# A change to a kernel

A Trainium2 kernel in Tile for eight cores. Each change is traced through the code before it is run; then its result is given, and at the end why.

## The inputs

From the reference program:

~~~python
kernel_name = 'mk_adj_preln_d1_adj_r2_1bc152'
_drawn_inputs = setup_float32
def setup_float32(seed: int=0):
    np.random.seed(seed)
    _w = jnp.asarray
    def _rec_inputs():
        import jax
        import jax.numpy as jnp
        _gk = jax.random.key(0)
        x = -0.0002928 + 1 * jax.random.normal(jax.random.fold_in(_gk, 1), (4096, 256), jnp.float32)
        _w = (1.0 + jnp.arange(4096, dtype=jnp.float32)) ** (-0.5)
        _w = _w / _w.mean()
        _pij = jnp.clip(0.00195312 * _w[:, None] * _w[None, :], 0.0, 1.0)
        _a = jax.random.uniform(jax.random.fold_in(_gk, 2), (4096, 4096)) < _pij
        _a = jnp.logical_or(_a, jnp.swapaxes(_a, -1, -2))
        _a = jnp.logical_or(_a, jnp.eye(4096, dtype=bool))
        _af = _a.astype(jnp.float32)
        _af = _af * jax.random.uniform(jax.random.fold_in(_gk, 3), (4096, 4096), jnp.float32, 0.05, 5.41998)
        adj = _af
        return (x, adj)
    x, adj = _rec_inputs()
    def _L0_gnn_setup():
        import jax, jax.numpy as jnp
        import numpy as np
        N = 4096
        D = 256
        key = jax.random.key(0)
        ks = jax.random.split(key, 6)
        s = 1.0 / np.sqrt(D)
        return {'x': jax.random.normal(ks[0], (N, D), jnp.float32), 'spatial_encoding': jax.random.normal(ks[1], (N, N), jnp.float32), 'edge_encoding': jax.random.normal(ks[2], (N, N), jnp.float32), 'Wq': jax.random.normal(ks[3], (D, D), jnp.float32) * s, 'bq': jnp.zeros((D,), jnp.float32), 'Wk': jax.random.normal(ks[4], (D, D), jnp.float32) * s, 'bk': jnp.zeros((D,), jnp.float32), 'Wv': jax.random.normal(ks[5], (D, D), jnp.float32) * s, 'bv': jnp.zeros((D,), jnp.float32)}
    _L0_gnn_all = _L0_gnn_setup()
    _L0_gnn_in = {k: v for k, v in _L0_gnn_all.items() if k in ('Wq', 'bq', 'Wk', 'bk', 'Wv', 'bv')}
    del _L0_gnn_all
    return {'x': x, 'adj': adj, 'L0_gnn_Wq': _L0_gnn_in['Wq'], 'L0_gnn_bq': _L0_gnn_in['bq'], 'L0_gnn_Wk': _L0_gnn_in['Wk'], 'L0_gnn_bk': _L0_gnn_in['bk'], 'L0_gnn_Wv': _L0_gnn_in['Wv'], 'L0_gnn_bv': _L0_gnn_in['bv']}
def setup_float32(seed=0):
    import zlib
    import numpy as np
    out = dict(_drawn_inputs(seed))
    spreads = {'L0_gnn_bq': (0.0, 0.71), 'L0_gnn_bk': (0.0, 0.8), 'L0_gnn_bv': (0.0, 0.1)}
    factors = {}
    for name, (base, spread) in spreads.items():
        noise = np.random.default_rng([zlib.crc32(name.encode()), seed]).standard_normal(out[name].shape)
        drawn = base * np.exp(spread * noise) if base else spread * noise
        out[name] = jnp.asarray(drawn.astype(out[name].dtype))
    for name, factor in factors.items():
        out[name] = (out[name] * factor).astype(out[name].dtype)
    return out
def setup_inputs():
    return {k: jnp.asarray(v).astype(jnp.bfloat16) for k, v in setup_float32(0).items()}
~~~

## The kernel

This version passes the check below.

~~~python
import concourse.bass as bass
from concourse import mybir
from concourse.masks import make_identity
F32 = mybir.dt.float32
BF16 = mybir.dt.bfloat16
U32 = mybir.dt.uint32
ALU = mybir.AluOpType
ACTF = mybir.ActivationFunctionType
AX = mybir.AxisListType
ENG = mybir.EngineType
GROUPS = [list(range(8))]
def input_shard_spec():
    return {}
def kernel(tc, ins, outs):
    nc = tc.nc
    x, adj = ins["x"], ins["adj"]
    Wq, bq, Wk = ins["L0_gnn_Wq"], ins["L0_gnn_bq"], ins["L0_gnn_Wk"]
    Wv, bv = ins["L0_gnn_Wv"], ins["L0_gnn_bv"]
    out = outs[0]
    pid_sp = nc.sync.partition_id()
    pid_act = nc.scalar.partition_id()
    def after(one, other):
        tc.add_manual_dep(
            one.ins, other.ins.name,
            mybir.DependencyInfo(mybir.DependencyClass.Sync, mybir.DependencyReason.DATA), reason="dma order",
        )
    with (
        tc.tile_pool(name="const", bufs=1) as cp,
        tc.tile_pool(name="work", bufs=3) as wp,
        tc.tile_pool(name="psS", bufs=3, space=bass.MemoryType.PSUM) as psS,
        tc.tile_pool(name="psO", bufs=1, space=bass.MemoryType.PSUM) as psO,
        tc.tile_pool(name="psM", bufs=1, space=bass.MemoryType.PSUM) as psM,
        tc.manual_schedule(engines={ENG.PE, ENG.Activation, ENG.DVE, ENG.SP}),
    ):
        def big(name):
            return psS.tile([128, 1024], F32, name=name, tag="s")
        def small(name, shape=(128, 4), dt=F32):
            return psM.tile(list(shape), dt, name=name, tag="m")
        xq = cp.tile([128, 2, 2, 256], BF16, name="xq")
        xv = x[:, :].rearrange("(a r b i p) d -> b a i r (p d)", a=4, r=8, b=2, i=32, p=2)
        for b in range(2):
            eng, pid = (nc.sync, pid_sp) if b == 0 else (nc.scalar, pid_act)
            eng.dma_start(
                out=xq[:, b].rearrange("q p d -> q (p d)"),
                in_=xv[b][:, :, bass.ds(pid, 1), :].rearrange("a i r e -> a i (r e)"),
            )
        wq_sb = cp.tile([128, 2, 256], BF16, name="wq_sb")
        wk_sb = cp.tile([128, 2, 256], BF16, name="wk_sb")
        wv_sb = cp.tile([128, 2, 256], BF16, name="wv_sb")
        brow = cp.tile([1, 256], BF16, name="brow")
        bvb = cp.tile([128, 256], BF16, name="bvb")
        nc.sync.dma_start(out=wq_sb[:], in_=Wq[:, :].rearrange("(h p) d -> p h d", p=128))
        nc.sync.dma_start(out=wk_sb[:], in_=Wk[:, :].rearrange("(h p) d -> p h d", p=128))
        nc.sync.dma_start(out=brow[:], in_=bq[:].rearrange("(o d) -> o d", o=1))
        nc.sync.dma_start(out=wv_sb[:], in_=Wv[:, :].rearrange("(h p) d -> p h d", p=128))
        eps = cp.tile([128, 1], F32, name="eps")
        nc.vector.memset(eps[:], 1e-5)
        ones = cp.tile([1, 8], BF16, name="ones")
        nc.vector.memset(ones[:], 1.0)
        junk = cp.tile([128, 2], F32, name="junk")
        nc.scalar.activation(out=junk[:, 0:1], in_=eps[:], func=ACTF.Sqrt)
        zeros = cp.tile([128, 512], BF16, name="zeros")
        nc.vector.memset(zeros[:], 0.0)
        warm = psO.tile([128, 512], F32, name="warm", tag="O")
        def keep_busy(n, cols=512):
            for _ in range(n):
                nc.tensor.matmul(warm[:, 0:cols], lhsT=zeros[:, 0:128], rhs=zeros[:, 0:cols], start=True, stop=True)
        keep_busy(9)
        ident = cp.tile([128, 128], BF16, name="ident")
        make_identity(nc, ident[:])
        identf = cp.tile([128, 128], F32, name="identf")
        make_identity(nc, identf[:])
        m2i = cp.tile([4, 4], F32, name="m2i")
        nc.gpsimd.tensor_scalar(out=m2i[:], in0=identf[0:4, 0:4], scalar1=-2.0, scalar2=None, op0=ALU.mult)
        V_own = cp.tile([128, 4, 257], BF16, name="V_own")
        nc.gpsimd.memset(V_own[:, :, 256:257], 1.0)
        adj_sb = [cp.tile([128, 4, 1024], BF16, name=f"adj{m}") for m in range(4)]
        av = adj[:, :].rearrange("(m r t j) (a k) -> m t a j r k", m=4, r=8, t=4, j=32, a=4)
        def load_adj(m, t):
            return nc.sync.dma_start(
                out=adj_sb[m][:, t, :],
                in_=av[m, t][:, :, bass.ds(pid_sp, 1), :].rearrange("a j r k -> a j (r k)"),
            )
        for t in range(2):
            load_adj(0, t)
        xr = cp.tile([128, 4, 256], BF16, name="xr")
        A = cp.tile([128, 2, 256], BF16, name="A")
        aps = big("aps")
        for mh in range(2):
            for kh in range(2):
                nc.tensor.matmul(
                    aps[:, 256 * mh : 256 * mh + 256], lhsT=wq_sb[:, kh, 128 * mh : 128 * mh + 128],
                    rhs=wk_sb[:, kh, :], start=(kh == 0), stop=(kh == 1),
                )
        hT_own = cp.tile([128, 2, 2, 128, 2], BF16, name="hT_own")
        sts, mvs, sds, rss, hns = [], [], [], [], []
        for b in range(2):
            sts.append(wp.tile([128, 2, 6], F32, name="st", tag="st", bufs=2))
            mvs.append(wp.tile([128, 2, 2], F32, name="mv", tag="mv", bufs=2))
            sds.append(wp.tile([128, 2], F32, name="sd", tag="sd", bufs=2))
            rss.append(wp.tile([128, 2], F32, name="rs", tag="rs", bufs=2))
            hns.append(wp.tile([128, 2, 256], BF16, name="hn", tag="hn", bufs=2))
        def ln_stats(b, p):
            nc.vector.bn_stats(out=sts[b][:, p, :], in_=xq[:, b, p, :])
        def ln_std(b):
            for p in range(2):
                nc.vector.bn_aggr(out=mvs[b][:, p, :], in_=sts[b][:, p, :])
            nc.scalar.activation(out=sds[b][:], in_=mvs[b][:, :, 1], func=ACTF.Sqrt, bias=eps[:], scale=1.0)
        def ln_scale(b):
            nc.vector.reciprocal(out=rss[b][:], in_=sds[b][:])
            for p in range(2):
                nc.vector.tensor_scalar(
                    out=hns[b][:, p, :], in0=xq[:, b, p, :], scalar1=mvs[b][:, p, 0:1], scalar2=rss[b][:, p : p + 1],
                    op0=ALU.subtract, op1=ALU.mult,
                )
        def ln_flip(b, p):
            hps = psS.tile([128, 2, 128], BF16, name="hps", tag="s")
            for dh in range(2):
                nc.tensor.transpose(hps[:, dh, :], hns[b][:, p, 128 * dh : 128 * dh + 128], ident[:])
            return nc.scalar.activation(out=hT_own[:, b, :, :, p], in_=hps[:], func=ACTF.Relu)
        bps = small("bps")
        for h in range(2):
            nc.tensor.matmul(
                bps[:, h : h + 1], lhsT=brow[:, 128 * h : 128 * h + 128], rhs=ones[:, 0:1], start=True, stop=True
            )
        bqc = cp.tile([128, 2], BF16, name="bqc")
        bp = cp.tile([128, 2], F32, name="bp")
        ln_stats(0, 0)
        ln_stats(0, 1)
        ln_std(0)
        ln_stats(1, 0)
        ln_scale(0)
        ln_flip(0, 0)
        ln_flip(0, 1)
        ln_stats(1, 1)
        ln_std(1)
        nc.scalar.copy(out=A[:].rearrange("d h e -> d (h e)"), in_=aps[:, 0:512])
        ln_scale(1)
        keep_busy(4)
        ln_flip(1, 0)
        last_relu = ln_flip(1, 1)
        nc.scalar.activation(out=junk[:, 1:2], in_=sds[1][:, 0:1], func=ACTF.Exp)
        nc.vector.tensor_copy(out=bqc[:], in_=bps[:, 0:2])
        bps2 = small("bps2")
        for eh in range(2):
            for kh in range(2):
                nc.tensor.matmul(
                    bps2[:, eh : eh + 1], lhsT=wk_sb[:, kh, 128 * eh : 128 * eh + 128], rhs=bqc[:, kh : kh + 1],
                    start=(kh == 0), stop=(kh == 1),
                )
        nc.vector.tensor_copy(out=bp[:], in_=bps2[:, 0:2])
        qp = cp.tile([128, 2, 2, 128, 2], BF16, name="qp")
        def q_proj(b):
            qps = big("qps")
            for eh in range(2):
                for dh in range(2):
                    nc.tensor.matmul(
                        qps[:, 256 * eh : 256 * eh + 256], lhsT=A[:, dh, 128 * eh : 128 * eh + 128],
                        rhs=hT_own[:, b, dh].rearrange("d c p -> d (c p)"), start=(dh == 0), stop=(dh == 1),
                    )
            for eh in range(2):
                nc.vector.tensor_scalar(
                    out=qp[:, eh, b].rearrange("e c p -> e (c p)"), in0=qps[:, 256 * eh : 256 * eh + 256],
                    scalar1=bp[:, eh : eh + 1], scalar2=1.0 / 32.0, op0=ALU.add, op1=ALU.mult,
                )
        keep_busy(1)
        q_proj(0)
        wvT = cp.tile([128, 2, 256], BF16, name="wvT")
        wps = small("wps", (128, 2, 256), BF16)
        for vh in range(2):
            for dh in range(2):
                nc.tensor.transpose(
                    wps[:, dh, 128 * vh : 128 * vh + 128], wv_sb[:, vh, 128 * dh : 128 * dh + 128], ident[:]
                )
        nc.scalar.copy(out=wvT[:], in_=wps[:])
        q_proj(1)
        keep_busy(6)
        def v_proj(b):
            vps = psO.tile([128, 512], F32, name="vps", tag="O")
            for p in range(2):
                for dh in range(2):
                    nc.tensor.matmul(
                        vps[:, 256 * p : 256 * p + 256], lhsT=hT_own[:, b, dh, :, p], rhs=wvT[:, dh, :],
                        start=(dh == 0), stop=(dh == 1),
                    )
            nc.scalar.copy(
                out=V_own[:, 2 * b : 2 * b + 2, 0:256], in_=vps[:].rearrange("q (p v) -> q p v", p=2)
            )
        hT = cp.tile([128, 8, 2, 2, 4, 64], BF16, name="hT")
        V = cp.tile([128, 8, 4, 257], BF16, name="V")
        xb = cp.tile([128, 4, 256], F32, name="xb")
        Stile, mxs, Sbs, PTs, Os, nms, sums = {}, {}, {}, {}, {}, {}, {}
        def open_tile(m, t):
            if (m, t) not in Stile:
                Stile[m, t] = big("S")
                Sbs[m, t] = wp.tile([128, 1024], F32, name="sb", tag="sb", bufs=9)
            if m not in mxs:
                mxs[m] = wp.tile([128, 3, 4], F32, name="mx", tag="mx")
            return Stile[m, t]
        def qk_bank(m, t, bank, rhs):
            S = open_tile(m, t)
            c0 = 32 * m + 16 * (t % 2)
            for dh in range(2):
                for a in range(4):
                    nc.tensor.matmul(
                        S[32 * a : 32 * a + 32, 512 * bank : 512 * bank + 512],
                        lhsT=qp[:, dh, t // 2, c0 : c0 + 16, :].rearrange("e c p -> e (c p)"), rhs=rhs(dh, a),
                        start=(dh == 0), stop=(dh == 1), tile_position=(0, 32 * a),
                    )
        def qk_half(m, t, b):
            qk_bank(m, t, b, lambda dh, a: hT[:, :, b, dh, a, :])
        def add_half(m, t, b):
            nc.vector.tensor_tensor_reduce(
                out=Sbs[m, t][:].rearrange("q (r b c) -> q r b c", r=8, b=2)[:, :, b, :],
                in0=Stile[m, t][:, 512 * b : 512 * b + 512].rearrange("q (r c) -> q r c", r=8),
                in1=adj_sb[m][:, t, :].rearrange("q (r b c) -> q r b c", r=8, b=2)[:, :, b, :],
                scale=1.0, scalar=-3.0e38, op0=ALU.add, op1=ALU.max, accum_out=mxs[m][:, 1 + b, t : t + 1],
            )
        def join_halves(m):
            nc.vector.tensor_tensor(out=mxs[m][:, 0, :], in0=mxs[m][:, 1, :], in1=mxs[m][:, 2, :], op=ALU.max)
        def qk(m, t):
            for h in range(2):
                qk_bank(m, t, h, lambda dh, a: hT[:, 4 * h : 4 * h + 4, :, dh, a, :])
        def add(m, t):
            nc.vector.tensor_tensor_reduce(
                out=Sbs[m, t][:], in0=Stile[m, t][:], in1=adj_sb[m][:, t, :],
                scale=1.0, scalar=-3.0e38, op0=ALU.add, op1=ALU.max, accum_out=mxs[m][:, 0, t : t + 1],
            )
        def mx_flip(m, t0=0, t1=4):
            n = t1 - t0
            mps = small("mps", (4, 128))
            nc.tensor.transpose(mps[0:n], mxs[m][:, 0, t0:t1], identf[:])
            mr = wp.tile([4, 4, 32], F32, name="mr", tag="mr")
            mr1 = wp.tile([4, 32], F32, name="mr1", tag="mr1")
            nc.vector.tensor_reduce(
                out=mr1[0:n], in_=mps[0:n].rearrange("t (a j) -> t j a", a=4), axis=AX.X, op=ALU.max
            )
            nc.vector.tensor_copy(out=mr[0:n], in_=mr1[0:n].unsqueeze(1).to_broadcast([n, 4, 32]))
            sums[m, t0] = mr
        def mx_back(m, t0=0, t1=4):
            n = t1 - t0
            nps = small("nps")
            nc.tensor.matmul(
                nps[:, 0:n], lhsT=sums[m, t0][0:n].rearrange("t a j -> t (a j)"), rhs=m2i[0:n, 0:n],
                start=True, stop=True,
            )
            nm = wp.tile([128, 4], F32, name="nm", tag="nm")
            nc.scalar.copy(out=nm[:, 0:n], in_=nps[:, 0:n])
            if m not in PTs:
                PTs[m] = cp.tile([128, 16, 4, 32], U32, name=f"PT{m}")
            for t in range(t0, t1):
                P = wp.tile([128, 1024], BF16, name="P", tag="P", bufs=5)
                Ps[m, t] = P
                nc.scalar.activation(
                    out=P[:], in_=Sbs[m, t][:], func=ACTF.Exp, bias=nm[:, t - t0 : t - t0 + 1], scale=2.0
                )
        Ps = {}
        def flip(m, t):
            nc.vector.transpose(
                out=PTs[m][:, :, t, :], in_=Ps[m, t][:].bitcast(U32).rearrange("q (b i) -> q b i", i=32)
            )
        def values(m, ks, c0=0, c1=257):
            PTb = PTs[m][:].bitcast(BF16).rearrange("k b t (j p) -> k b (t j) p", p=2)
            if m not in Os and c0 == 0:
                Os[m] = psO.tile([128, 512], F32, name="O", tag="O")
            O = Os.get(m)
            if c0 == 128:
                Os["high"] = small("high", (128, 129))
                O = Os["high"]
            for k in ks:
                b, r, p = k // 16, (k // 2) % 8, k % 2
                nc.tensor.matmul(
                    O[:, 0 : c1 - c0], lhsT=PTb[:, 2 * r + b, :, p], rhs=V[:, r, 2 * b + p, c0:c1],
                    start=(k == 0), stop=(k == 31),
                )
        every = cp.tile([128, 4, 8, 256], BF16, name="every")
        ob = cp.tile([128, 4, 256], BF16, name="ob")
        ri = cp.tile([128, 4], F32, name="ri")
        def norm(m, c0=0, c1=256):
            O = Os["high"] if c0 else Os[m]
            if c1 == 256:
                nc.vector.reciprocal(out=ri[:, m : m + 1], in_=(O[:, 128:129] if c0 else O[:, 256:257]))
            nc.vector.scalar_tensor_tensor(
                out=ob[:, m, c0:c1], in0=O[:, 0 : c1 - c0], scalar=ri[:, m : m + 1], in1=xb[:, m, c0:c1],
                op0=ALU.mult, op1=ALU.add,
            )
        def norm_aside(m):
            nc.vector.reciprocal(out=ri[:, m : m + 1], in_=Os[m][:, 256:257])
            ot = wp.tile([128, 256], F32, name="ot", tag="ot", bufs=2)
            nc.scalar.activation(out=ot[:], in_=Os[m][:, 0:256], func=ACTF.Copy, scale=ri[:, m : m + 1])
            nc.gpsimd.tensor_tensor(out=ob[:, m, :], in0=ot[:], in1=xb[:, m, :], op=ALU.add)
        with tc.collective(replica_groups=GROUPS, shared_outs=[hT[:], V[:]], sems=4) as cc:
            s = cc.sems
            n, trig = [], []
            for b in range(2):
                n.append(cc.remote_dma_broadcast_einops(
                    hT[:, :, b].rearrange("d r h a c -> d r (h a c)"),
                    hT_own[:, b].rearrange("d h c p -> d (h c p)"),
                    remote_sem=s[b], repeat="R p f -> S p R f",
                ))
                trig.append(cc.last_trigger)
            for k in range(2):
                cc.wait_inc(s[k], n[k], acquire=[hT[:, :, k]])
            after(load_adj(0, 2), last_relu)
            load_adj(0, 3)
            for t in range(4):
                load_adj(1, t)
            for t in range(2):
                qk_half(0, t, 0)
                add_half(0, t, 0)
            qk_half(0, 2, 0)
            def send_v(b):
                v_proj(b)
                n.append(cc.remote_dma_broadcast_einops(
                    V[:, :, 2 * b : 2 * b + 2].rearrange("d r m c -> d r (m c)"),
                    V_own[:, 2 * b : 2 * b + 2].rearrange("d m c -> d (m c)"),
                    remote_sem=s[2 + b], repeat="R p f -> S p R f",
                ))
                trig.append(cc.last_trigger)
            send_v(0)
            after(load_adj(2, 0), trig[2])
            load_adj(2, 1)
            for t in range(2):
                qk_half(0, t, 1)
                add_half(0, t, 1)
            qk_half(0, 2, 1)
            for b in range(2):
                add_half(0, 2, b)
            for b in range(2):
                qk_half(0, 3, b)
            for b in range(2):
                add_half(0, 3, b)
            join_halves(0)
            send_v(1)
            after(load_adj(2, 2), trig[3])
            load_adj(2, 3)
            nc.sync.dma_start(
                out=xr[:],
                in_=x[:, :].rearrange("(a r j) d -> j a r d", a=4, r=8)[:, :, bass.ds(pid_sp, 1), :].rearrange(
                    "j a r d -> j (a r) d"
                ),
            )
            nc.sync.dma_start(out=bvb[:], in_=bv[:].rearrange("(o d) -> o d", o=1).to_broadcast([128, 256]))
            for t in range(4):
                load_adj(3, t)
            for k in range(2, 4):
                cc.wait_inc(s[k], n[k], acquire=[V[:, :, 2 * k - 4 : 2 * k - 2]])
        xb_add = nc.gpsimd.tensor_tensor(
            out=xb[:], in0=xr[:],
            in1=bvb[:].unsqueeze(1).to_broadcast([128, 4, 256]), op=ALU.add,
        )
        after(xb_add, trig[3])
        ov = out[:, :].rearrange("(m r j) d -> m j r d", m=4, r=8)
        with tc.collective(replica_groups=GROUPS, shared_outs=[every[:]], sems=5) as cc:
            sem = iter(cc.sems)
            def send(m, c0=0, c1=256):
                one = next(sem)
                n = cc.remote_dma_broadcast_einops(
                    every[:, m, :, c0:c1], ob[:, m, c0:c1], remote_sem=one, repeat="R p f -> S p R f"
                )
                cc.wait_inc(one, n, acquire=[every[:, m, :, c0:c1]])
            def store(m):
                nc.sync.dma_start(out=ov[m], in_=every[:, m])
            qk(1, 0)
            add(1, 0)
            qk(1, 1)
            mx_flip(0)
            qk(1, 2)
            mx_back(0)
            add(1, 1)
            add(1, 2)
            flip(0, 0)
            qk(1, 3)
            add(1, 3)
            flip(0, 1)
            qk(2, 0)
            flip(0, 2)
            qk(2, 1)
            mx_flip(1)
            flip(0, 3)
            qk(2, 2)
            mx_back(1)
            values(0, range(32))
            add(2, 0)
            add(2, 1)
            flip(1, 0)
            add(2, 2)
            flip(1, 1)
            flip(1, 2)
            flip(1, 3)
            norm_aside(0)
            send(0)
            qk(2, 3)
            qk(3, 0)
            add(2, 3)
            mx_flip(2)
            qk(3, 1)
            mx_back(2)
            values(1, range(20))
            add(3, 0)
            add(3, 1)
            flip(2, 0)
            flip(2, 1)
            mx_flip(3, 0, 2)
            values(1, range(20, 32))
            qk(3, 2)
            norm_aside(1)
            mx_back(3, 0, 2)
            send(1)
            qk(3, 3)
            flip(2, 2)
            flip(2, 3)
            add(3, 2)
            add(3, 3)
            values(2, range(10))
            mx_flip(3, 2, 4)
            values(2, range(10, 15))
            mx_back(3, 2, 4)
            values(2, range(15, 32))
            flip(3, 0)
            flip(3, 1)
            flip(3, 2)
            flip(3, 3)
            norm(2)
            send(2)
            values(3, range(32), 128, 257)
            norm(3, 128, 256)
            send(3, 128, 256)
            values(3, range(32), 0, 128)
            norm(3, 0, 128)
            send(3, 0, 128)
            for m in range(4):
                store(m)
~~~

## The check

Each version is built for the chip and then run in the instruction-level simulator with its race detector on. The run must end, and the outputs must be finite and agree with the reference within bounds. A version can fail by a data race, a semaphore race, a deadlock, NaN or inf, wrong values, a read of memory that it has not written, or a refusal by the build. The simulator fills memory that was never written with NaN and refuses most reads of bytes that still belong to an earlier tile. Tile gives a tile its slot at its first write; tiles of one tag take their slots in the order in which the code first writes them, while other ready work may be reordered; a deadlock over slots is found when the kernel is built.

## Change 1, to the kernel above

~~~diff
--- before.py
+++ after.py
@@ -226,6 +226,16 @@
                 out=Sbs[m, t][:], in0=Stile[m, t][:], in1=adj_sb[m][:, t, :],
                 scale=1.0, scalar=-3.0e38, op0=ALU.add, op1=ALU.max, accum_out=mxs[m][:, 0, t : t + 1],
             )
+        def add_aside(m, t):
+            nc.scalar.copy(out=Sbs[m, t][:], in_=Stile[m, t][:])
+            nc.gpsimd.tensor_tensor(out=Sbs[m, t][:], in0=Sbs[m, t][:], in1=adj_sb[m][:, t, :], op=ALU.add)
+            w = wp.tile([128, 512], F32, name="w", tag="w", bufs=1)
+            nc.gpsimd.tensor_tensor(out=w[:], in0=Sbs[m, t][:, 0:512], in1=Sbs[m, t][:, 512:1024], op=ALU.max)
+            for h in (256, 128):
+                nc.gpsimd.tensor_tensor(out=w[:, 0:h], in0=w[:, 0:h], in1=w[:, h : 2 * h], op=ALU.max)
+            return w
+        def max_aside(m, t, w):
+            nc.vector.tensor_reduce(out=mxs[m][:, 0, t : t + 1], in_=w[:, 0:128], axis=AX.X, op=ALU.max)
         def mx_flip(m, t0=0, t1=4):
             n = t1 - t0
             mps = small("mps", (4, 128))
@@ -362,7 +372,7 @@
             def store(m):
                 nc.sync.dma_start(out=ov[m], in_=every[:, m])
             qk(1, 0)
-            add(1, 0)
+            w1 = add_aside(1, 0)
             qk(1, 1)
             mx_flip(0)
             qk(1, 2)
@@ -372,6 +382,7 @@
             flip(0, 0)
             qk(1, 3)
             add(1, 3)
+            max_aside(1, 0, w1)
             flip(0, 1)
             qk(2, 0)
             flip(0, 2)
@@ -380,8 +391,8 @@
             flip(0, 3)
             qk(2, 2)
             mx_back(1)
+            w2 = add_aside(2, 0)
             values(0, range(32))
-            add(2, 0)
             add(2, 1)
             flip(1, 0)
             add(2, 2)
@@ -393,14 +404,16 @@
             qk(2, 3)
             qk(3, 0)
             add(2, 3)
+            max_aside(2, 0, w2)
+            w3 = add_aside(3, 0)
             mx_flip(2)
             qk(3, 1)
             mx_back(2)
             values(1, range(20))
-            add(3, 0)
             add(3, 1)
             flip(2, 0)
             flip(2, 1)
+            max_aside(3, 0, w3)
             mx_flip(3, 0, 2)
             values(1, range(20, 32))
             qk(3, 2)
~~~

### Trace

1. The diff, hunk by hunk.
- Hunk 1 defines `add_aside` and `max_aside`. They touch `Sbs`, `Stile`, `adj_sb`, a new tag `w` ([128, 512] F32, `bufs=1`) and `mxs[m][:, 0, t]`.
- Hunk 2 turns `add(1, 0)` into `w1 = add_aside(1, 0)`.
- Hunk 3 puts `max_aside(1, 0, w1)` after `add(1, 3)`.
- Hunk 4 puts `w2 = add_aside(2, 0)` after `mx_back(1)` and drops `add(2, 0)`.
- Hunk 5 adds `max_aside(2, 0, w2)` and `w3 = add_aside(3, 0)` after `add(2, 3)`, drops `add(3, 0)`, and adds `max_aside(3, 0, w3)` before `mx_flip(3, 0, 2)`.

2. Operand legality. `nc.scalar.copy(out=Sbs[m, t][:], in_=Stile[m, t][:])` is ScalarE reading two PSUM banks, 1024 fp32, into SBUF. The Trainium skill's advanced-details page allows one instruction to read several PSUM banks. The Pool operands are `Sbs`, `adj_sb` and `w`, all in SBUF, so the rule that GpSimd cannot touch PSUM is kept; this is what the copy is for. `adj_sb[m][:, t, :]` is [128, 1024] BF16 against [128, 1024] F32, the same shape pairing that `add` gave VectorE. GpSimd's elementwise path computes in fp32 per the skill's GPSIMD page, and nothing printed there forbids a bf16 second input. All operands start at partition 0, so no VectorE quadrant question arises.

3. Values. Is the maximum complete? First `w` = max of columns 0..511 and 512..1023, giving 512 partial maxima. Trip h=256 combines `w[:, 0:256]` with `w[:, 256:512]`; trip h=128 combines `w[:, 0:128]` with `w[:, 128:256]`. The final `tensor_reduce` reads `w[:, 0:128]`, so 1024 / 8 = 128 partials cover every column. The in-place outputs match in0 element by element, and in1 is disjoint from the output. The sum is S + adj in fp32, as the old instruction had it with scale 1.0. The column order of `Sbs` agrees too, since `qk` for m≥1 writes S in plain r order and `add` used unpermuted views.

4. Is every `mxs` byte written before `mx_flip` reads it? For m=1, columns 1, 2 and 3 come from `add`, column 0 from `max_aside(1, 0, w1)`, all before `mx_flip(1)`. For m=2, `max_aside(2, 0, w2)` precedes `mx_flip(2)`. For m=3, `mx_flip(3, 0, 2)` needs columns 0 and 1: `add(3, 1)` and `max_aside(3, 0, w3)` both stand above it. `mx_flip(3, 2, 4)` is untouched. The tag `mx` with 3 slots sees its fourth tile first written by `add(3, 1)`, long after `mx_flip(0)` last read `mxs[0]`.

5. Could the single `w` slot deadlock? w2's first write, the Pool max, must follow the release of w1, which is `max_aside(1, 0, w1)` on VectorE. That instruction precedes `flip(0, 1)` and waits only on Pool's w1 chain, which waits on ScalarE's copy of S(1,0). w3's first write follows `max_aside(2, 0, w2)`, written one line above `add_aside(3, 0)`. Each release therefore precedes the next first write in code order, so no loop closes here.

6. The ScalarE queue is in code order. Copy(1,0) sits before `mx_back(0)`; it needs `qk(1, 0)`, which PE issues before `qk(1, 1)` and `mx_flip(0)`. Copy(2,0) sits after the Exps of m=1. Those Exps write the fifth to eighth P tiles; with five slots, the sixth to eighth need `flip(0, 0)`, `flip(0, 1)` and `flip(0, 2)`, which precede `mx_flip(1)` on VectorE. The Exp bias needs nps(1), which PE produces after `qk(2, 2)`. PE's `qk(2, 2)` needs the slot of S(1,3), freed by `add(1, 3)`. No link returns to copy(2,0).

7. The `s` slots (3). `qk(1, 3)` takes the slot of S(1,0), freed now by copy(1,0). `qk(2, 0)`, `qk(2, 1)`, `qk(2, 2)` take those of (1,1), (1,2), (1,3). `qk(2, 3)` takes S(2,0)'s and so waits for copy(2,0); PE reaches it after `values(0, range(32))`, and that work depends on PTs[0], not on S(2,0). `qk(3, 0)`, `qk(3, 1)`, `qk(3, 2)` take (2,1), (2,2), (2,3). `qk(3, 3)` waits on copy(3,0). That copy is behind `norm_aside(0)`'s activation, which needs `values(0, ...)` and a reciprocal, both already earlier. All advance.

8. The `sb` slots (9). First writes keep the order (0,0)..(0,3), (1,0)..(1,3), (2,0), ... The ninth, (2,0), takes an unused slot. (2,1), (2,2), (2,3), (3,0) reuse (0,0) to (0,3), whose last reads are the Exps of `mx_back(0)`. (3,1), (3,2), (3,3) reuse the slots of (1,0), (1,1), (1,2), read last by `mx_back(1)`. The new ScalarE writer does not break the order, because copy(2,0) stands above `add(2, 1)` and copy(3,0) below `add(2, 3)`.

9. The single `m` bank: mps and nps alternate. mps(1) needs column 0 of `mxs[1]`, hence Pool's first chain; nps(0)'s release is the nm copy on ScalarE, behind copy(1,0) only. mps(2) needs Pool's second chain, fed by copy(2,0), already placed before. mps(3,0) needs w3's chain, fed by copy(3,0), which precedes the `mx_back(2)` work. VectorE meets `max_aside(3, 0, w3)` after `flip(2, 1)`, fed by Exp(2,1), which in turn needs `mx_flip(2)`, earlier on VectorE.

10. Pool neighbours. Pool is absent from `manual_schedule(engines=...)`, so its order is the scheduler's. Its other work is `xb_add`, which waits on trig[3], and the adds of `norm_aside`. Which engine carries the collective's triggers and waits is not printed. If Pool carried `cc.wait_inc` for send(0), w3's chain could stand behind it; every core has its send(0) before that, needing only m=0 data and earlier work, so no cross-core cycle is visible.

11. Data races. `Sbs(1,0)` is written by ScalarE, rewritten by Pool, then read by ScalarE's Exp. These are whole-tile accesses that Tile orders with semaphores, and the Exp also waits through nm, which depends on the maximum. The skill's GPSIMD page warns that consecutive Pool instructions do not synchronise the Q7 cores; here each chained instruction reads only its own partitions, so no core reads another's output. PSUM: ScalarE reads S(1,0)'s two banks after PE has finished them, and PE writes other slots meanwhile.

12. Space. `w` adds 2 KiB per partition. The large items (adj 32 KiB, PT 32, sb 36, hT, V and every about 48, P 10) make about 158 KiB, with roughly 35 KiB of smaller ones, under the usable 208.

13. Weighing. The riskiest new access is Pool's reuse of the one `w` slot while VectorE still has to read it; `max_aside(1, 0, w1)` and `max_aside(2, 0, w2)`, each above the next `add_aside`, close it. The remaining doubt is the unprinted Pool order around the collective and the mixed-dtype Pool add. The forecast is a pass.

Verdict before the run: it passes the check (chance of passing: 85 in 100).

### Result

The version was refused by the build.

~~~text
AssertionError: tensor_tensor on nc.gpsimd: max with in0 dt.float32, in1 dt.float32 and out dt.float32 has no Pool-engine datapath: with a floating-point out the Pool engine runs only pow, or add, subtract and mult on floating-point inputs (neuron-cc: NCC_IBIR766 "the Pool engine only supports pow/add/subtract/mult for float TensorTensor", or NCC_IXCG966 / NCC_IXCG083 when in0 is a 32- or 64-bit integer); use nc.vector.tensor_tensor
~~~

## Trying a fix

The message names a `max` on `nc.gpsimd` with in0, in1 and out all float32, and says that the Pool engine runs only pow, add, subtract and mult there. `add_aside` writes such a `max` into the F32 tile `w` from the two halves of `Sbs[m, t]`; the two trips of `for h in (256, 128)` repeat the slip. Trace step 2 checked memory and dtypes, not the operation. The `add` above them is a supported one. The repair tried here takes every maximum off Pool while keeping the ScalarE copy and the Pool add. `max_aside` already reduces on VectorE before the `mx_flip` that reads its column, so it can read all 1024 columns of the sum; `w` then has no use, and `add_aside` hands back `Sbs[m, t]`.

~~~diff
--- before.py
+++ after.py
@@ -230,11 +230,7 @@
             nc.scalar.copy(out=Sbs[m, t][:], in_=Stile[m, t][:])
             nc.gpsimd.tensor_tensor(out=Sbs[m, t][:], in0=Sbs[m, t][:], in1=adj_sb[m][:, t, :], op=ALU.add)
-            w = wp.tile([128, 512], F32, name="w", tag="w", bufs=1)
-            nc.gpsimd.tensor_tensor(out=w[:], in0=Sbs[m, t][:, 0:512], in1=Sbs[m, t][:, 512:1024], op=ALU.max)
-            for h in (256, 128):
-                nc.gpsimd.tensor_tensor(out=w[:, 0:h], in0=w[:, 0:h], in1=w[:, h : 2 * h], op=ALU.max)
-            return w
+            return Sbs[m, t]
         def max_aside(m, t, w):
-            nc.vector.tensor_reduce(out=mxs[m][:, 0, t : t + 1], in_=w[:, 0:128], axis=AX.X, op=ALU.max)
+            nc.vector.tensor_reduce(out=mxs[m][:, 0, t : t + 1], in_=w[:], axis=AX.X, op=ALU.max)
         def mx_flip(m, t0=0, t1=4):
             n = t1 - t0
~~~

No maximum is left on Pool, and its remaining float `add` is on the message's list. `max_aside` covers all 1024 columns and waits for that add. The new reader holds an `sb` slot longer, but only (1,0)'s is reused, by `add(3, 1)`, which comes after both `max_aside(1, 0, w1)` and the Exp. Dropping `w` frees 2 KiB per partition. The remaining risk is a second refusal, of the mixed-dtype Pool add, or Pool's order beside the collective; both look small. Chance of passing: 88 in 100.

The patched version passed the check.

The run confirms that the Pool `add` with a BF16 second input builds and that the slots and collectives still work out, in the check only, since the patched version was not run on a chip. The patch cures the fault for the check. It gives up the folding on Pool: each of the three `max_aside` calls now reduces 1024 columns on VectorE, not 128. That is as many columns as `add` passed over there before the change; for these three tiles only the sum and the read of PSUM have left VectorE. The try's remark that the new reader holds an `sb` slot longer is wrong: the Exp waits for this maximum through `nm`, so it was and stays the last reader of the slot.

## Why change 1 failed

The deciding rule comes from the build's message: the operation of a `tensor_tensor` on Pool has to be one that Pool runs for the operands' dtypes, and a maximum with a floating-point out is not. Before the change these lines were protected by their engine: `add` did sum and maximum in one VectorE `tensor_tensor_reduce` with `op1=ALU.max`. The Pool `add` in `norm_aside` was already of an allowed kind.

On a chip. The build refuses this version, so no program exists and nothing reaches a chip.

The trace in hindsight. Step 2 went wrong. It settled the dtype question with "nothing printed there forbids a bf16 second input". That closes on the absence of a rule, and it never asked whether Pool has the operation itself. Step 3 then worked out the arithmetic of the three `ALU.max` instructions per call as if they could be built.

The printed code gave a cue: the Pool arithmetic printed in the passing kernel is `ALU.add` or `ALU.mult`, and the maxima are on `nc.vector`. That was no proof, but it showed that max on Pool was an engine and operation pair with no precedent in that code.

Step 13 put its remaining doubt on the unprinted Pool order and on the mixed-dtype Pool add, and called the single `w` slot the riskiest access. The patched version keeps that add and passes. Step 10 supposed that `cc.wait_inc` might hold Pool; by default it executes nothing and holds no engine. Its list of Pool's other work also left out the `m2i` multiply and the `V_own` memset, neither of which bears on the refusal. The slot order of step 8, on which the patched version also rests, holds on recount.

To carry over. When a change moves elementwise work to `nc.gpsimd`, check each pair of operation and dtype against what Pool supports, not only operand memory and shape: by this message a `tensor_tensor` with a floating-point out may be pow, or add, subtract or mult on floating-point inputs, but not max.
